# A change to a kernel

A Trainium2 kernel in raw Bass for eight cores. Each change is traced through the code before it is run; then its result is given, and at the end why.

## The inputs

The reference program's inputs, by name, type and shape, before any split over the cores:

~~~text
L0_attn_x: float32 [8, 2048, 1024]
L0_attn_Wq: float32 [1024, 1024]
L0_attn_Wk: float32 [1024, 1024]
L0_attn_Wv: float32 [1024, 1024]
L0_attn_Wo: float32 [1024, 1024]
L0_attn_Wd: float32 [1, 1024]
L0_attn_bd: float32 [1]
L0_attn_out_scale: float32 [1]
L0_ffn_kernel: float32 [1024, 1024]
L0_ffn_bias: float32 [1024]
L0_ffn_a: float32 [1024, 16]
L0_ffn_b: float32 [16, 1024]
L1_attn_W_write: float32 [1024, 1024]
L1_attn_W_read: float32 [1024, 1024]
L1_attn_decay: float32 []
L1_attn_log_alpha: float32 []
L1_ffn_W1: float32 [4096, 1024]
L1_ffn_b1: float32 [4096]
L1_ffn_W2: float32 [1024, 4096]
L1_ffn_b2: float32 [1024]
~~~

## The kernel

This version passes the check below. Parts that the changes do not touch are left out, as marked.

~~~python
import numpy as np
import ml_dtypes
import concourse.bass as bass
import concourse.mybir as mybir
from concourse.bass_utils import run_bass_kernel_spmd
F32 = mybir.dt.float32
BF16 = mybir.dt.bfloat16
FP8 = mybir.dt.float8e4
AF = mybir.ActivationFunctionType
ALU = mybir.AluOpType
AX = mybir.AxisListType
D = 1024
T = 2048
NC8 = 8
NT = 4
TS = 512
NCH = 16
DFF = 4096
NF = 32
CH = 2064
PAD = 16
NEG = -1.0e30
MAGIC = 12582912.0
EPS_LN = 1.0e-5
EPS_BN = 1.0e-5
EPS_LD = 1.0e-8
S_RX, S_CT, S_B1, S_IN = 0, 16, 80, 112
S_N = 128
class Queue:
    def __init__(self, nc, ctx, name):
        cm = nc.semaphore("s_" + name)
        self.sem = cm.__enter__()
        ctx.append(cm)
        self.count = 0
        self.prog = []
    def do(self, fn, *after):
        self.count += 1
        self.prog.append((after, fn, self.sem, 1))
        return (self.sem, self.count)
    def quiet(self, fn, *after):
        self.prog.append((after, fn, None, 0))
    def emit(self, eng):
        seen = {}
        for after, fn, sem, inc in self.prog:
            for tok in after:
                if tok is None:
                    continue
                s, v = tok
# ... lines 49 to 51 left out
            inst = fn(eng)
            if inst is not None and inc:
                inst.then_inc(sem, inc)
class Chan:
    def __init__(self, nc, ctx, name):
        cm = nc.semaphore("d_" + name)
        self.sem = cm.__enter__()
        ctx.append(cm)
        self.count = 0
    def dma(self, q, dst, src, *after, **kw):
        self.count += 16
        q.prog.append((after, lambda e: e.dma_start(dst, src, **kw), self.sem, 16))
        return (self.sem, self.count)
def build_nc():
    nc = bass.Bass("TRN2", target_bir_lowering=False)
    ctx = []
    def din(name, shape, dt=F32):
        return nc.dram_tensor(name, shape, dt, kind="ExternalInput").ap()
    x_in = din("x", [T, D])
    Wq = din("Wq", [D, D])
# ... lines 72 to 80 left out
    WrT = din("WrT", [D, D])
    W1T = din("W1T", [D, DFF])
    W2T = din("W2T", [DFF, D])
    b2_in = din("b2", [1, D])
    small_in = din("small", [128, S_N])
    tabF = din("tabF", [128, 2048])
    negT = din("negT", [128, 1024], BF16)
    ident_in = din("ident", [128, 128], BF16)
    out = nc.dram_tensor("out", [T, D], F32, kind="ExternalOutput").ap()
    res_d = nc.dram_tensor("res_d", [T, D], F32, kind="Internal").ap()
    bnc = nc.dram_tensor("bnc", [1, 16], F32, kind="Internal").ap()
    def sb(name, shape, dt):
        cm = nc.sbuf_tensor(name, shape, dt)
        h = cm.__enter__()
        ctx.append(cm)
        return h
    def chan(name):
        return Chan(nc, ctx, name)
    XN = sb("XN", [128, NC8 * CH], BF16)
    V = sb("V", [128, NCH * 1024], BF16)
    R = [sb(f"R{k}", [128, 8192], BF16) for k in range(6)]
    P = sb("P", [128, NCH * 512], BF16)
    XR = sb("XR", [128, 4096], F32)
    ident = sb("identS", [128, 128], BF16)
    MS = sb("MS", [128, 512], F32)
    CV = sb("CV", [128, 512], F32)
    b2r = sb("b2r", [128, 1024], F32)
    xnat = sb("xnat", [128, 2048], BF16)
    small = sb("smallS", [128, S_N], F32)
    col = sb("col", [128, 208], F32)
    A8 = sb("A8", [128, 1024], FP8)
    Rf = [r.ap().bitcast(F32) for r in R]
    R8 = [r.ap().bitcast(FP8) for r in R]
    PF = P.ap().bitcast(F32)
    mask = [Rf[0][:, 512 * k:512 * k + 512] for k in range(3)]
    Bc = Rf[0][:, 1536:2048]
    DT = Rf[0][:, 2048:2560]
    b0r = Rf[0][:, 2560:3584]
    NG = R[0][:, 7168:7680]
    A8b = sb("A8b", [128, 1024], FP8)
    A8s = [A8[:, :], A8b[:, :]]
    wdr = PF[:, 0:1024]
    wdj = P[:, 6144:7168]
# ... lines 124 to 127 left out
    slot4 += [Rf[4][:, 1024 * k:1024 * k + 1024] for k in range(4)]
    rbuf = [slot4[c % 6] for c in range(NCH)]
    st_slot = [slot4[6], slot4[7], Rf[1][:, 2048:3072], Rf[1][:, 3072:4096]]
    pb = []
    for k in range(8):
        cm = nc.psum_tensor(f"pb{k}", [128, 512], F32)
# ... lines 134 to 140 left out
    sp = Queue(nc, ctx, "sp")
    ncol = [0]
    def cols(n=1):
        a = ncol[0]
        ncol[0] += n
        assert ncol[0] <= 208
        return col[:, a:a + n]
# ... lines 148 to 162 left out
    thr, nthr = cols(2), cols(2)
    eg, gam, lg, alp = cols(), cols(), cols(), cols()
    rx = cols(16)
    osc = small[:, S_IN + 1:S_IN + 2]
    ldb_t = cols(16)
    def ps_ring():
        freed = [None] * 8
        nxt = [0]
        def take():
            b = nxt[0]
            nxt[0] = (b + 1) % 8
            return b
        return freed, take
    freed, take = ps_ring()
    def group(b, pairs, osl=None):
        n = len(pairs)
        tok = None
        for k, pr in enumerate(pairs):
            lhs, rhs = pr[0], pr[1]
            toks = list(pr[2:])
            if k == 0:
                toks += [freed[b]]
            o = pb[b][:, :] if osl is None else pb[b][:, 0:osl]
            fn = (lambda t, o=o, lhs=lhs, rhs=rhs, f=(k == 0), l=(k == n - 1):
                  t.matmul(o, lhs, rhs, start=f, stop=l))
            if k == n - 1:
                tok = pe.do(fn, *toks)
            else:
                pe.quiet(fn, *toks)
        return tok
    def xn(dc, t0, n):
        a = dc * CH + PAD + t0
        return XN[:, a:a + n]
    def xkey(dc, i):
        a = dc * CH + PAD - 1 + 128 * i
        return XN[:, a:a + 128]
    ch_c = [chan(f"c{k}") for k in range(9)]
    t_small = ch_c[0].dma(act, small[:, :], small_in)
    t_ident = ch_c[1].dma(act, ident[:, :], ident_in)
    dve.quiet(lambda v: v.memset(c_eps, EPS_LN))
    dve.quiet(lambda v: v.memset(c_eld, EPS_LD))
    t_cst = dve.do(lambda v: v.memset(c_mh, -0.5))
    t_z = None
    for dc in range(NC8):
        t_z = dve.do(lambda v, dc=dc: v.memset(XN[:, dc * CH:dc * CH + PAD], 0.0))
    def rows(w, k, n=1):
        if n == 1:
            return bass.AP(w.tensor, k * 128 * D, [[D, 128], [1, D]])
        return bass.AP(w.tensor, k * 128 * D, [[D, 128], [128 * D, n], [1, D]])
    ch_v = [chan(f"wv{k}") for k in range(8)]
    ch_o = [chan(f"wo{k}") for k in range(8)]
    t_v, t_o = [], []
    for k in range(8):
        t_v.append(ch_v[k].dma(pool, R[0][:, k * 1024:(k + 1) * 1024], rows(Wv, k)))
        t_o.append(ch_o[k].dma(pool, R[1][:, k * 1024:(k + 1) * 1024], rows(WoT, k)))
    xr = [XR[:, 1024 * k:1024 * k + 1024] for k in range(4)]
    xna = [xnat[:, 0:1024], xnat[:, 1024:2048]]
    ch_x = [chan(f"x{k}") for k in range(4)]
    ch_ys = [chan(f"ys{k}") for k in range(6)]
    xr_free = [None] * 4
    nat_free = [()] * 2
    st_free = [None] * 2
    seq = [0]
    def ln_stats(buf, *after):
        n = seq[0]
        seq[0] += 1
        a, b = n % 2, n % 3
        ta = dve.do(lambda v: v.bn_stats(st[a][:, 0:6], buf[:, 0:512]), st_free[a], after[0])
        tb = dve.do(lambda v: v.bn_stats(st[a][:, 6:12], buf[:, 512:1024]), after[-1])
        tc = dve.do(lambda v: v.bn_aggr(mv[b], st[a]), ta, tb)
        st_free[a] = tc
        td = act.do(lambda s: s.activation(lnv[b], mv[b][:, 1:2], AF.Ln, bias=c_eps), tc, t_cst)
        te = act.do(lambda s: s.activation(rs[b], lnv[b], AF.Exp, scale=-0.5), td)
        return n, b, tc, te
    def ln_norm(h, buf):
        n, b, tc, te = h
        o = xna[n % 2]
        tok = dve.do(lambda v: v.tensor_scalar(o, buf, mv[b][:, 0:1], rs[b], ALU.subtract, ALU.mult),
                     te, *nat_free[n % 2])
        return tok
    def ln_turn(h, tok):
        n = h[0]
        o = xna[n % 2]
        b = take()
        t = None
        for dc in range(NC8):
            fn = (lambda p, dc=dc: p.transpose(pbB[b][:, dc * 128:(dc + 1) * 128],
                                               o[:, dc * 128:(dc + 1) * 128], ident[:, :]))
            if dc == 0:
                pe.quiet(fn, tok, freed[b], t_ident)
            elif dc < 7:
                pe.quiet(fn)
            else:
                t = pe.do(fn)
        nat_free[n % 2] = (t,)
        return b, t
    XN3 = XN.ap().rearrange("p (a c) -> p a c", a=NC8)
    def ln_land(bt, c, eng):
        b, t = bt
        tok = eng.do(lambda v: (v.copy if eng is act else v.tensor_copy)(
            XN3[:, :, PAD + 128 * c:PAD + 128 * c + 128],
            pbB[b].rearrange("p (a c) -> p a c", a=NC8)), t, t_z)
        freed[b] = tok
        return tok
    Wvo = R[2]
    def ev_act_scale(o, b, scale, tok, *after):
        t = act.do(lambda s: s.activation(o, pb[b][:, :], AF.Copy, scale=scale), tok, *after)
        freed[b] = t
        return t
    def ev_act(o, b, tok, *after, n=512):
        t = act.do(lambda s: s.copy(o, pb[b][:, 0:n]), tok, *after)
        freed[b] = t
        return t
    banks = [take() for _ in range(8)]
    vo_done = [None] * 8
    for k in range(8):
        for dc in range(8):
            fn = (lambda t, k=k, dc=dc: t.matmul(
                pb[banks[dc]][:, :], R[0][:, k * 1024 + dc * 128:k * 1024 + (dc + 1) * 128],
                R[1][:, k * 1024:k * 1024 + 512], start=(k == 0), stop=(k == 7)))
            if k == 7:
# ... lines 284 to 287 left out
    for dc in range(8):
        wvo_tok[2 * dc] = ev_act_scale(Wvo[:, dc * 1024:dc * 1024 + 512], banks[dc], osc, vo_done[dc], t_small)
    def vo_second(dc):
        b = take()
        tok = group(b, [(R[0][:, k * 1024 + dc * 128:k * 1024 + (dc + 1) * 128],
                         R[1][:, k * 1024 + 512:k * 1024 + 1024]) for k in range(8)])
        wvo_tok[2 * dc + 1] = ev_act_scale(Wvo[:, dc * 1024 + 512:dc * 1024 + 1024], b, osc, tok)
        return tok
    xn_tok = [None] * NCH
# ... lines 297 to 301 left out
    def x_load(c):
        gate = t_o[6] if c == 0 else None
        x_tok[c] = ch_x[c % 4].dma(sp, xr[c % 4], bass.AP(x_in.tensor, c * 128 * D, [[D, 128], [1, D]]),
                                   xr_free[c % 4], gate)
    def ln0_a(c):
        h0[c] = ln_stats(xr[c % 4], x_tok[c])
    def ln0_b(c):
        nrm[c] = ln_norm(h0[c], xr[c % 4])
        xr_free[c % 4] = nrm[c]
        o = xna[h0[c][0] % 2]
        lgt[c] = dve.do(lambda v: v.scalar_tensor_tensor(
            wdj, o, 1.0, wdr, ALU.mult, ALU.mult, accum_out=logit[:, c:c + 1]),
            wd_tok[0], nrm[c], lgt[c - 1] if c else None)
        if c + 4 < NCH:
            x_load(c + 4)
    def ln0_c(c):
        bt = ln_turn(h0[c], nrm[c])
        nat_free[h0[c][0] % 2] += (lgt[c],)
        xn_tok[c] = ln_land(bt, c, act)
# ... lines 321 to 329 left out
    for dc in range(8):
# ... lines 331 to 346 left out
    def vproj(c, W, wt):
        for hf in range(2):
            b = take()
            prs = []
            for dc in range(NC8):
                prs.append((xn(dc, 128 * c, 128), W[:, dc * 1024 + hf * 512:dc * 1024 + hf * 512 + 512],
                            wt[2 * dc + hf]) + ((xn_tok[c],) if dc == 0 else ()))
            tok = group(b, prs)
            vtok[c][hf] = ev_act(V[:, c * 1024 + hf * 512:c * 1024 + hf * 512 + 512], b, tok)
        return tok
# ... lines 357 to 369 left out
    t1 = act.do(lambda s: s.activation(eg, small[:, S_IN + 2:S_IN + 3], AF.Exp, scale=-1.0), t_small)
    t_al = act.do(lambda s: s.activation(alp, small[:, S_IN + 3:S_IN + 4], AF.Exp))
    t1 = dve.do(lambda v: v.tensor_scalar_add(gam, eg, 1.0), t1)
    t1 = dve.do(lambda v: v.reciprocal(gam, gam), t1)
    t_lg = act.do(lambda s: s.activation(lg, gam, AF.Ln), t1)
    t_rx = act.do(lambda s: s.activation(rx, small[:, S_RX:S_RX + 16], AF.Exp, scale=lg), t_lg)
    t1 = dve.do(lambda v: v.tensor_scalar(ldt, logit, small[:, S_IN:S_IN + 1], None, ALU.add), lgt[15])
    t1 = act.do(lambda s: s.activation(ldt, ldt, AF.Exp, scale=-1.0), t1)
    t1 = dve.do(lambda v: v.tensor_scalar_add(ldt, ldt, 1.0), t1)
    t1 = dve.do(lambda v: v.reciprocal(ldt, ldt), t1)
# ... lines 380 to 382 left out
    def ldb(j, i):
        return ldb_c[j][:, i:i + 1]
# ... lines 385 to 389 left out
    for dc in range(8):
        for hf in range(2):
            b = take()
            t_wm = group(b, [(R[3][:, k * 1024 + dc * 128:k * 1024 + (dc + 1) * 128],
                              R[4][:, k * 1024 + hf * 512:k * 1024 + hf * 512 + 512],
                              t_ww[k // 4], t_wr[k // 4]) for k in range(8)])
            wp_tok[2 * dc + hf] = ev_act_scale(
                Wp[:, dc * 1024 + hf * 512:dc * 1024 + hf * 512 + 512], b, alp, t_wm, t_al, *nrm[12:])
    G = R[5]
    g_tok = [None] * 16
    t_gm = None
    for dc in range(8):
        for hf in range(2):
            b = take()
            t_gm = group(b, [(R[0][:, k * 1024 + dc * 128:k * 1024 + (dc + 1) * 128],
                              R[1][:, k * 1024 + hf * 512:k * 1024 + hf * 512 + 512],
                              t_q[k // 4], t_k[k // 4]) for k in range(8)])
            g_tok[2 * dc + hf] = ev_act_scale(
                G[:, dc * 1024 + hf * 512:dc * 1024 + hf * 512 + 512], b, 1.0 / 32.0, t_gm)
    kqf = [Rf[3][:, 0:2048], Rf[3][:, 2048:4096], Rf[4][:, 0:2048], Rf[4][:, 2048:4096]]
    ch_kn = [chan(f"kn{k}") for k in range(4)]
    ch_t = [chan(f"t{k}") for k in range(3)]
    ngm = A8.ap().bitcast(BF16)
    t_b2 = ch_c[3].dma(sp, b2r[:, :], bass.AP(b2_in.tensor, 0, [[0, 128], [1, D]]))
    t_m1 = ch_c[6].dma(sp, MS[:, :], tabF[:, 1024:1536])
    t_c1 = ch_c[7].dma(sp, CV[:, :], tabF[:, 1536:2048])
    t_n1 = ch_c[8].dma(sp, ngm, negT[:, 512:1024])
    t_kn = []
    for k in range(4):
        t_kn.append(ch_kn[k].dma(sp, kqf[k], rows(kern, 2 * k, 2), t_wm))
    t_tab = ch_t[0].dma(sp, Rf[0][:, 1536:2560], tabF[:, 0:1024], t_gm)
    t_ng = ch_t[1].dma(sp, NG, negT[:, 0:512])
    t_b0 = ch_t[2].dma(sp, b0r, bass.AP(b0_in.tensor, 0, [[0, 128], [1, D]]))
    for k in range(4):
        t1 = dve.do(lambda v, k=k: v.reduce_max(wmx[:, k:k + 1], kqf[k], axis=AX.X,
                                                apply_absolute_value=True), t_kn[k])
    t1 = dve.do(lambda v: v.reduce_max(wmx[:, 4:5], wmx[:, 0:4], axis=AX.X), t1)
    t1 = pool.do(lambda g: g.tensor_reduce(wmr[0:1, :], wmx[:, 4:5], axis=AX.C, op=ALU.max), t1)
    ch_bn = chan("bn")
    t1 = ch_bn.dma(pool, bnc[0:1, 0:1], wmr[0:1, :], t1)
    t1 = ch_bn.dma(pool, wmr, bass.AP(bnc.tensor, 0, [[0, 128], [1, 1]]), t1)
    t1 = dve.do(lambda v: v.tensor_scalar_mul(s0, wmr, 1.0 / 7.0), t1)
    t_r0 = dve.do(lambda v: v.reciprocal(r0, s0), t1)
    t_kq = []
    for k in range(4):
        t1 = dve.do(lambda v, k=k: v.tensor_scalar(kqf[k], kqf[k], r0, MAGIC, ALU.mult, ALU.add), t_r0)
        t_kq.append(dve.do(lambda v, k=k: v.tensor_scalar(kqf[k], kqf[k], -MAGIC, s0, ALU.add, ALU.mult), t1))
    Wf = R[2]
    wf_tok = [None] * 16
    def lora(dc, hf):
        b = take()
        tok = pe.do(lambda t: t.matmul(pb[b][:, :], aTs[:, dc * 128:(dc + 1) * 128],
                                       bms[:, hf * 512:hf * 512 + 512], start=True, stop=True),
                    t_a, t_b, freed[b])
        nat_free[0] = nat_free[1] = (tok,)
        src = kqf[dc // 2][:, (dc % 2) * 1024 + hf * 512:(dc % 2) * 1024 + hf * 512 + 512]
        t = dve.do(lambda v: v.tensor_tensor(Wf[:, dc * 1024 + hf * 512:dc * 1024 + hf * 512 + 512],
                                             pb[b][:, :], src, ALU.add), tok, t_kq[dc // 2], t_vp)
        freed[b] = t
        wf_tok[2 * dc + hf] = t
    gt = [None] * 8
    def gproj(j):
        for ec in range(8):
            b = take()
            prs = [(G[:, dc * 1024 + ec * 128:dc * 1024 + (ec + 1) * 128], xn(dc, TS * j, TS),
                    g_tok[2 * dc + ec // 4]) for dc in range(8)]
            prs[0] = prs[0] + tuple(xn_tok[4 * j:4 * j + 4])
            tok = group(b, prs)
            gt[ec] = ev_act(g_sb[:, ec * 512:(ec + 1) * 512], b, tok, t_gm)
            yield ec, tok
    ch_st = [chan(f"st{k}") for k in range(4)]
    st_used = [None] * 4
    st_n = [0]
    st_land = [None] * 64
    def stat_load(u):
        k = u % 4
        if u < 32:
            dc, q = divmod(u, 4)
            src = bass.AP(W1T.tensor, 128 * dc * DFF + q * 1024, [[DFF, 128], [1, 1024]])
        else:
            src = rows(W2T, u - 32)
        fr = st_used[k] if u >= 4 else wf_tok[15]
        st_land[u] = ch_st[k].dma(sp, st_slot[k], src, fr)
    def stat_unit(n=1):
        for _ in range(n):
            u = st_n[0]
            if u >= 64:
                return
            st_n[0] += 1
            k = u % 4
            st_used[k] = act.do(lambda s, k=k, u=u: s.activation(
                st_slot[k], st_slot[k], AF.Abs, accum_out=wsum[:, u:u + 1]), st_land[u], t_ldb[2])
            if u + 4 < 64:
                stat_load(u + 4)
    t_thr = [None]
    ch_bt = chan("bt")
    def thr_sums():
        dve.quiet(lambda v: v.reduce_sum(gs[:, 0:1], wsum[:, 0:32], axis=AX.X), st_used[3])
        tb = dve.do(lambda v: v.reduce_sum(gs[:, 1:2], wsum[:, 32:64], axis=AX.X))
        t1 = pool.do(lambda g: g.tensor_reduce(gsr[0:1, :], gs, axis=AX.C, op=ALU.add), tb)
        t1 = ch_bt.dma(sp, bnc[0:1, 2:4], gsr[0:1, :], t1)
        t_thr[0] = ch_bt.dma(sp, gsr, bass.AP(bnc.tensor, 2, [[0, 128], [1, 2]]), t1)
    def thr_scale():
        t1 = pool.do(lambda g: g.tensor_scalar(gsr, gsr, 1.0 / (DFF * D), EPS_BN, ALU.mult, ALU.add), t_thr[0])
        pool.quiet(lambda g: g.tensor_scalar(thr, gsr, 0.5, None, ALU.mult), t1)
        t_thr[0] = pool.do(lambda g: g.tensor_scalar(nthr, gsr, -0.5, None, ALU.mult))
    mk_free = [None] * 3
    mk_tok = {}
    p_tok = [None] * NCH
    sgrp = [(j, i) for j in range(NT) for i in range(4 * j, NCH)]
    def mask_make(n):
        if n >= len(sgrp):
            return
        j, i = sgrp[n]
        k = i - 4 * j
        m = n % 3
        if k < 4:
            w = 128 * (k + 1)
            u0 = 384 - 128 * k
            t1 = dve.do(lambda v: v.scalar_tensor_tensor(
                mask[m][:, 0:w], DT[:, u0:u0 + w], ld[:, i:i + 1], NG[:, u0:u0 + w], ALU.mult, ALU.add),
                t_ld, t_tab, t_ng, mk_free[m])
            mk_tok[n] = act.do(lambda s: s.activation(mask[m][:, 0:w], mask[m][:, 0:w], AF.Exp), t1)
        else:
            mk_tok[n] = act.do(lambda s: s.activation(
                mask[m], Bc, AF.Exp, bias=ldb(j, i), scale=ld[:, i:i + 1]), t_ldb[j], t_tab, mk_free[m])
    def scores0(j):
        for i in range(4 * j, NCH):
            n = sgrp.index((j, i))
            k = i - 4 * j
            w = 128 * (k + 1) if k < 4 else 512
            m = n % 3
            b = take()
            tok = group(b, [(xn(ec, 128 * i, 128), g_sb[:, ec * 512:ec * 512 + w], gt[ec], xn_tok[i])
                            for ec in range(8)], osl=w)
            mask_make(n + 2)
            t3 = dve.do(lambda v, i=i, b=b, m=m, w=w: v.tensor_tensor(
                P[:, i * 512:i * 512 + w], pb[b][:, 0:w], mask[m][:, 0:w], ALU.mult), tok, mk_tok[n])
            mk_free[m] = t3
            freed[b] = t3
            p_tok[i] = t3
            yield k
    xb_tok = [None] * NCH
    xl_tok = [None] * NCH
    y_tok = [None] * NCH
    b2_tok = [None] * NCH
    ch_xp = [chan(f"xp{k}") for k in range(6)]
    def resid_load(c):
        fr = wf_tok[15] if c < 6 else y_tok[c - 6]
        xl_tok[c] = ch_xp[c % 6].dma(pool, rbuf[c], bass.AP(x_in.tensor, c * 128 * D, [[D, 128], [1, D]]), fr)
    def resid_bias(c):
        xb_tok[c] = pool.do(lambda g: g.tensor_add(rbuf[c], rbuf[c], b0r), xl_tok[c], t_b0)
    ln1_open = []
    def out0(c):
        bs = [take(), take()]
        m = c % 4
        n_s = NCH - c
        seqs = []
        for hf in range(2):
            for d in range(8):
                seqs.append((hf, xn(d, 128 * c, 128), Wf[:, d * 1024 + hf * 512:d * 1024 + hf * 512 + 512],
                             (wf_tok[2 * d + hf],)))
            for i in range(c, NCH):
                seqs.append((hf, P[:, i * 512 + 128 * m:i * 512 + 128 * m + 128],
                             V[:, i * 1024 + hf * 512:i * 1024 + hf * 512 + 512], (p_tok[i], vtok[i][hf])))
        tot = 8 + n_s
        cnt = [0, 0]
        toks = [None, None]
        for hf, lhs, rhs, af in seqs:
            f, l = cnt[hf] == 0, cnt[hf] == tot - 1
            cnt[hf] += 1
            af = af + ((freed[bs[hf]],) if f else ())
            fn = (lambda t, hf=hf, lhs=lhs, rhs=rhs, f=f, l=l:
                  t.matmul(pb[bs[hf]][:, :], lhs, rhs, start=f, stop=l))
            if l:
                toks[hf] = pe.do(fn, *af)
            else:
                pe.quiet(fn, *af)
        buf = rbuf[c]
        te = []
        for hf in range(2):
            t = dve.do(lambda v, hf=hf: v.tensor_tensor(
                buf[:, hf * 512:hf * 512 + 512], pb[bs[hf]][:, :], buf[:, hf * 512:hf * 512 + 512], ALU.add),
                toks[hf], xb_tok[c])
            freed[bs[hf]] = t
            te.append(t)
        h = ln_stats(buf, te[0], te[1])
        b = h[1]
        ta = dve.do(lambda v: v.tensor_scalar_add(r1[b], rs[b], 1.0), h[3])
        tb = dve.do(lambda v: v.tensor_scalar(nm[b], mv[b][:, 0:1], rs[b], -1.0, ALU.mult, ALU.mult))
        tn = ln_norm(h, buf)
        tr = act.do(lambda s: s.activation(buf, buf, AF.Identity, bias=nm[b], scale=r1[b]), tn, tb)
        b2_tok[c] = pool.do(lambda g: g.tensor_add(buf, buf, b2r[:, :]), tr, t_b2)
        ln1_open.append((c, h, tn))
        return toks[1]
    def turn1():
        c, h, tn = ln1_open.pop(0)
        bt = ln_turn(h, tn)
        xn_tok[c] = ln_land(bt, c, act if c == 15 else dve)
    def scores1(j):
        for i in range(4 * j + 4):
            k = i - 4 * j
            off = 128 * k if k > 0 else 0
            n = TS - off
            b = take()
            prs = [(xkey(ec, i), xn(ec, TS * j + off, n)) for ec in range(8)]
            prs[0] = prs[0] + (xn_tok[i], t_z) + tuple(xn_tok[4 * j:4 * j + 4])
            tok = group(b, prs, osl=n)
            a = i * 512
            if k >= 0:
                t = dve.do(lambda v, b=b, a=a, off=off, n=n: v.tensor_tensor(
                    P[:, a + off:a + 512], pb[b][:, 0:n], MS[:, 0:n], ALU.mult), tok, t_ms)
            else:
                t = dve.do(lambda v, b=b, a=a, k=k: v.scalar_tensor_tensor(
                    P[:, a:a + 512], pb[b][:, :], rx[:, -k - 1:-k], CV[:, :], ALU.mult, ALU.mult),
                    tok, t_rx, t_cv)
            freed[b] = t
            p_tok[i] = t
            yield i
    def pv1(c):
        m = c % 4
        buf = rbuf[c]
        for hf in range(2):
            b = take()
            tok = group(b, [(P[:, i * 512 + 128 * m:i * 512 + 128 * m + 128],
                             V[:, i * 1024 + hf * 512:i * 1024 + hf * 512 + 512], p_tok[i], vtok[i][hf])
                            for i in range(c + 1)])
            t = dve.do(lambda v, hf=hf, b=b: v.tensor_tensor(
                buf[:, hf * 512:hf * 512 + 512], pb[b][:, :], buf[:, hf * 512:hf * 512 + 512], ALU.add),
                tok, b2_tok[c])
            freed[b] = t
        y_tok[c] = ch_ys[c % 6].dma(pool, bass.AP(res_d.tensor, c * 128 * D, [[D, 128], [1, D]]), buf, t)
    xrs = [XR[:, 1024 * k:1024 * k + 1024] for k in range(4)]
    stage = st_slot + xrs
    ch_g = [chan(f"g{k}") for k in range(8)]
    stage_free = [None] * 8
    order = [0, 1, 2, 3] * 8 + [0, 1, 4, 5, 6, 7] * 6
    q_n = [0]
    q_a = [None, None]
    w1_tok = [None] * 4
    w2_tok = [None] * NF
    def w1q(fb, dc, f0, n):
        a = (fb % 2) * 8192 + dc * 1024 + f0
        return R8[5 if fb < 2 else 2][:, a:a + n]
    def w2q(fc, c0, n):
        a = (fc % 16) * 1024 + c0
        return R8[fc // 16][:, a:a + n]
    def quant_unit(*after):
        u = q_n[0]
        if u >= 64:
            return
        q_n[0] += 1
        s = order[u]
        if u < 32:
            fb, dc = divmod(u, 8)
            src = bass.AP(W1T.tensor, 128 * dc * DFF + fb * 1024, [[DFF, 128], [1, 1024]])
            dst = w1q(fb, dc, 0, 1024)
            e = 0
        else:
            fc = u - 32
            src = rows(W2T, fc)
            dst = w2q(fc, 0, 1024)
            e = 1
        t = ch_g[s].dma(sp, stage[s], src, stage_free[s])
        a = u % 2
        ta = dve.do(lambda v: v.tensor_scalar(A8s[a], stage[s], nthr[:, e:e + 1], None, ALU.is_lt, saturate=False),
                    t, q_a[a], t_thr[0])
        return (u, s, a, e, dst, ta)
    def quant_land(hq, *after):
        u, s, a, e, dst, ta = hq
        tb = dve.do(lambda v: v.scalar_tensor_tensor(
            dst, stage[s], thr[:, e:e + 1], A8s[a], ALU.is_gt, ALU.subtract, saturate=False), ta, *after)
        q_a[a] = tb
        stage_free[s] = tb
        if u < 32:
            w1_tok[u // 8] = tb
        else:
            w2_tok[u - 32] = tb
    q_open = []
    def quant(n, *after):
        for _ in range(n):
            hq = quant_unit()
            if hq is not None:
                q_open.append(hq)
            while len(q_open) > (1 if hq is not None else 0):
                quant_land(q_open.pop(0), *after)
    t_o0 = [None] * NCH
    mask_make(0)
    mask_make(1)
    for ec, t_g in gproj(0):
        pass
    t1 = dve.do(lambda v: v.scalar_tensor_tensor(MS[:, :], MS[:, :], lg, ngm, ALU.mult, ALU.add),
                t_lg, t_m1, t_n1)
    t_ms = act.do(lambda s: s.activation(MS[:, :], MS[:, :], AF.Exp), t1)
    t_cv = act.do(lambda s: s.activation(CV[:, :], CV[:, :], AF.Exp, scale=lg), t_c1)
    for j in range(NT):
        for k in scores0(j):
            if j == 0 and 6 <= k < 14:
                lora(k - 6, 0)
                lora(k - 6, 1)
            if j > 0 and k % 2 == 1:
                stat_unit()
        if j == 0:
# ... lines 693 to 695 left out
                resid_load(c)
            for c in range(4):
                resid_bias(c)
        for m in range(4):
            c = 4 * j + m
            t_o0[c] = out0(c)
            if m > 0:
                turn1()
            if m == 0 and j > 0 and j < 3:
                resid_load(c + 4)
                resid_load(c + 5)
            if m == 2 and j < 3:
                resid_bias(4 * j + 4)
                resid_bias(4 * j + 5)
            stat_unit(3)
            if c == 9:
                thr_sums()
        if j + 1 < NT:
            for ec, t_g in gproj(j + 1):
                if ec % 2 == 1:
                    stat_unit()
            turn1()
        if j == 2:
            thr_scale()
            for k in range(4):
                stage_free[k] = st_used[k]
        t_v1 = None
        for m in range(4):
            if j == 3 and m == 2:
                turn1()
            t_v1 = vproj(4 * j + m, Wp, wp_tok)
            stat_unit()
            if j == 2:
                quant(1, t_g)
            if j == 3:
                quant(1 + m // 2, t_o0[15])
        for i in scores1(j):
            if i % 2 == 1:
                stat_unit()
                if j == 2:
                    quant(1, t_g)
                if j == 3:
                    for k in range(4):
                        stage_free[4 + k] = stage_free[4 + k] or t_v1
                    quant(1, t_o0[15])
        for m in range(4):
            c = 4 * j + m
            pv1(c)
            stat_unit()
            if j == 2:
                quant(1, t_g)
            if j == 3:
                quant(3, t_o0[15])
            if m in (1, 2) and j < 3:
                resid_load(c + 5)
            if m == 3 and j < 3:
                resid_bias(4 * j + 6)
                resid_bias(4 * j + 7)
    def hid(fc):
        return V[:, fc * 512:fc * 512 + 512]
    h_tok = [None] * NF
    def ffn1(j, fc):
        fb, f0 = fc // 8, (fc % 8) * 128
        b = take()
        prs = [(w1q(fb, dc, f0, 128), xn(dc, TS * j, TS)) for dc in range(8)]
        prs[0] = prs[0] + (w1_tok[fb],)
        tok = group(b, prs)
        t = act.do(lambda s: s.activation(hid(fc), pb[b][:, :], AF.Relu,
                                          bias=small[:, S_B1 + fc:S_B1 + fc + 1]), tok)
        freed[b] = t
        h_tok[fc] = t
    r_tok = [None] * NCH
    ch_out = [[chan(f"out{k}{h}") for h in range(2)] for k in range(6)]
    ch_yl = [chan(f"yl{k}") for k in range(6)]
    out_tok = [()] * NCH
    def res_load(c):
        fr = out_tok[c - 6] if c >= 6 else y_tok[10:]
        r_tok[c] = ch_yl[c % 6].dma(sp, rbuf[c], bass.AP(res_d.tensor, c * 128 * D, [[D, 128], [1, D]]),
                                    y_tok[c], *fr)
    def store(c, hf, tok):
        out_tok[c] += (ch_out[c % 6][hf].dma(
            sp, bass.AP(out.tensor, c * 128 * D + 512 * hf, [[D, 128], [1, 512]]),
            rbuf[c][:, 512 * hf:512 * hf + 512], tok),)
    def out1(c):
        m = c % 4
        buf = rbuf[c]
        for hf in range(2):
            b = take()
            tok = group(b, [(hid(fc)[:, 128 * m:128 * m + 128], w2q(fc, hf * 512, 512),
                             h_tok[fc], w2_tok[fc]) for fc in range(NF)])
            t = dve.do(lambda v, hf=hf, b=b: v.tensor_tensor(
                buf[:, hf * 512:hf * 512 + 512], pb[b][:, :], buf[:, hf * 512:hf * 512 + 512], ALU.add),
                tok, r_tok[c])
            freed[b] = t
            store(c, hf, t)
        return tok
    XR8 = XR.ap().bitcast(FP8)
    w2lo = R8[0].rearrange("p (a c) -> p a c", a=16)
    w2hi = R8[1].rearrange("p (a c) -> p a c", a=16)
    def halves(q):
        f = slice(4 * q, 4 * q + 4)
        return {"11": w2lo[:, f, 0:512], "12": w2lo[:, f, 512:1024],
                "21": w2hi[:, f, 0:512], "22": w2hi[:, f, 512:1024]}
    sums = {"12+22": XR8[:, 0:8192], "21+11": XR8[:, 8192:16384], "11-22": R8[4][:, 8192:16384]}
    s_tok = {}
    def w2_sum(name, q, *after):
        h = halves(q)
        if name in sums:
            dst = sums[name].rearrange("p (a c) -> p a c", a=16)[:, 4 * q:4 * q + 4, :]
        else:
            dst = h["12" if name == "11+12" else "21"]
        a, op, b = h[name[0:2]], name[2], h[name[3:5]]
        s_tok[name, q] = dve.do(lambda v: v.tensor_tensor(
            dst, a, b, ALU.add if op == "+" else ALU.subtract, saturate=False), w2_tok[31], *after)
    def w2_blk(name, f):
        if name in sums:
            return sums[name][:, f * 512:f * 512 + 512], s_tok[name, f // 4]
        if name == "11":
            return w2q(f, 0, 512), None
        if name == "11+12":
            return w2q(f, 512, 512), s_tok[name, f // 4]
        if name == "22":
            return w2q(16 + f, 512, 512), None
        return w2q(16 + f, 0, 512), s_tok[name, f // 4]
    Hv = V.ap().rearrange("p (a c) -> p a c", a=NF)
    dbuf = {"5": P[:, 0:2048], "2": P[:, 2048:4096], "1": P[:, 4096:6144], "6": P[:, 6144:8192],
            "7": xnat[:, :]}
    d_free = {k: None for k in dbuf}
    d_tok = {}
    def diff(k, m):
        t1, t2 = slice(128 * m, 128 * m + 128), slice(128 * m + 128, 128 * m + 256)
        lo, hi = slice(0, 16), slice(16, 32)
        x, y = {"5": ((lo, t1), (hi, t1)), "2": ((lo, t2), (hi, t2)), "1": ((lo, t1), (hi, t2)),
                "6": ((lo, t2), (lo, t1)), "7": ((hi, t1), (hi, t2))}[k]
        dst = dbuf[k].rearrange("p (a c) -> p a c", a=16)
        d_tok[k] = dve.do(lambda v: v.tensor_tensor(dst, Hv[:, x[0], x[1]], Hv[:, y[0], y[1]], ALU.subtract),
                          h_tok[15] if k == "6" else h_tok[31], d_free[k])
    def pair(c):
        m = c % 4
        r = {"11": rbuf[c][:, 0:512], "12": rbuf[c][:, 512:1024],
             "21": rbuf[c + 1][:, 0:512], "22": rbuf[c + 1][:, 512:1024]}
        done = {"11": r_tok[c], "12": r_tok[c], "21": r_tok[c + 1], "22": r_tok[c + 1]}
        def product(k, name):
            prs = []
            for f in range(16):
                blk, bt = w2_blk(name, f)
                if k == "3":
                    prs.append((hid(f)[:, 128 * m:128 * m + 128], blk, h_tok[f], bt))
                elif k == "4":
                    prs.append((hid(16 + f)[:, 128 * m + 128:128 * m + 256], blk, h_tok[16 + f], bt))
                else:
                    prs.append((dbuf[k][:, f * 128:f * 128 + 128], blk, d_tok[k], bt))
            b = take()
            tok = group(b, prs)
            if k in dbuf:
                d_free[k] = tok
            return b, tok
        def gather(bt, *parts):
            b, tok = bt
            for blk, op in parts:
                done[blk] = dve.do(lambda v, blk=blk, op=op: v.tensor_tensor(
                    r[blk], r[blk] if op == ALU.subtract else pb[b][:, :],
                    pb[b][:, :] if op == ALU.subtract else r[blk], op), tok, done[blk])
            freed[b] = done[parts[-1][0]]
        add, sub = ALU.add, ALU.subtract
        if m == 0:
            for k in "52167":
                diff(k, m)
        gather(product("3", "12+22"), ("12", add), ("22", add))
        gather(product("4", "21+11"), ("21", add), ("11", add))
        gather(product("5", "22"), ("11", add), ("12", sub))
        store(c, 1, done["12"])
        if m == 0:
            diff("5", 2)
        gather(product("2", "11"), ("21", add), ("22", sub))
        store(c + 1, 0, done["21"])
        if m == 0:
            diff("2", 2)
        gather(product("1", "11-22"), ("11", add), ("22", add))
        if m == 0:
            diff("1", 2)
        gather(product("6", "11+12"), ("22", add))
        store(c + 1, 1, done["22"])
        if m == 0:
            diff("6", 2)
        gather(product("7", "21+22"), ("11", add))
        store(c, 0, done["11"])
        if m == 0:
            diff("7", 2)
    first3 = [(n, q) for n in ("12+22", "21+11", "11-22") for q in range(4)]
    t_f2 = None
    for j in range(NT):
        for fc in range(NF):
            ffn1(j, fc)
            if j == 0 and fc == 0:
                quant(25)
                for c in range(6):
                    res_load(c)
            if j == 1 and fc == 0:
                for n in ("11+12", "21+22"):
                    for q in range(4):
                        w2_sum(n, q, t_f2, s_tok["12+22", q], s_tok["21+11", q])
        if j == 0:
            for m in range(4):
                t_f2 = out1(m)
                for n, q in first3[3 * m:3 * m + 3]:
                    w2_sum(n, q)
                res_load(m + 6)
        else:
            for u in range(2):
                c = 4 * j + 2 * u
                pair(c)
                for k in range(2):
                    if c + k + 6 < NCH:
                        res_load(c + k + 6)
    sp.prog.append((tuple(t for o in out_tok[10:] for t in o), lambda e: None, None, 0))
    with nc.Block() as blk:
        @blk.tensor
        def _(t):
            pe.emit(t)
        @blk.vector
        def _(v):
            dve.emit(v)
        @blk.scalar
        def _(s):
            act.emit(s)
        @blk.gpsimd
        def _(g):
            pool.emit(g)
        @blk.sync
        def _(s):
            sp.emit(s)
    for cm in reversed(ctx):
        cm.__exit__(None, None, None)
# ... lines 930 to 955 left out
    def c(x):
        return np.ascontiguousarray(np.asarray(x, dtype=f))
# ... lines 958 to 993 left out
~~~

## The check

Each version is built for the chip and then run in the instruction-level simulator with its race detector on. The run must end, and the outputs must be finite and agree with the reference within bounds. A version can fail by a data race, a semaphore race, a deadlock, NaN or inf, wrong values, a read of memory that it has not written, or a refusal by the build. The simulator fills memory that was never written with NaN and refuses most reads of bytes that still belong to an earlier tile.

## Change 1, to the kernel above

~~~diff
--- before.py
+++ after.py
@@ -62,6 +62,10 @@
         self.count += 16
         q.prog.append((after, lambda e: e.dma_start(dst, src, **kw), self.sem, 16))
         return (self.sem, self.count)
+    def turn(self, q, dst, src, *after):
+        self.count += 16
+        q.prog.append((after, lambda e: e.dma_start_transpose(dst, src), self.sem, 16))
+        return (self.sem, self.count)
 def build_nc():
     nc = bass.Bass("TRN2", target_bir_lowering=False)
     ctx = []
@@ -102,8 +106,8 @@
     P = sb("P", [128, NCH * 512], BF16)
     XR = sb("XR", [128, 4096], F32)
     ident = sb("identS", [128, 128], BF16)
-    MS = sb("MS", [128, 512], F32)
-    CV = sb("CV", [128, 512], F32)
+    MC = sb("MC", [128, 1024], F32)
+    MS, CV = MC[:, 0:512], MC[:, 512:1024]
     b2r = sb("b2r", [128, 1024], F32)
     xnat = sb("xnat", [128, 2048], BF16)
     small = sb("smallS", [128, S_N], F32)
@@ -219,6 +223,7 @@
     xna = [xnat[:, 0:1024], xnat[:, 1024:2048]]
     ch_x = [chan(f"x{k}") for k in range(4)]
     ch_ys = [chan(f"ys{k}") for k in range(6)]
+    ch_yt = [chan(f"yt{k}") for k in range(6)]
     xr_free = [None] * 4
     nat_free = [()] * 2
     st_free = [None] * 2
@@ -264,6 +269,11 @@
             pbB[b].rearrange("p (a c) -> p a c", a=NC8)), t, t_z)
         freed[b] = tok
         return tok
+    ch_tr = [chan(f"tr{k}") for k in range(2)]
+    def ln_turn_dma(h, tok, c):
+        a = h[0] % 2
+        xn_tok[c] = ch_tr[a].turn(sp, XN3[:, :, PAD + 128 * c:PAD + 128 * c + 128], xna[a], tok)
+        nat_free[a] = (xn_tok[c],)
     Wvo = R[2]
     def ev_act_scale(o, b, scale, tok, *after):
         t = act.do(lambda s: s.activation(o, pb[b][:, :], AF.Copy, scale=scale), tok, *after)
@@ -411,8 +421,8 @@
     ch_t = [chan(f"t{k}") for k in range(3)]
     ngm = A8.ap().bitcast(BF16)
     t_b2 = ch_c[3].dma(sp, b2r[:, :], bass.AP(b2_in.tensor, 0, [[0, 128], [1, D]]))
-    t_m1 = ch_c[6].dma(sp, MS[:, :], tabF[:, 1024:1536])
-    t_c1 = ch_c[7].dma(sp, CV[:, :], tabF[:, 1536:2048])
+    t_m1 = ch_c[6].dma(sp, MS, tabF[:, 1024:1536])
+    t_c1 = ch_c[7].dma(sp, CV, tabF[:, 1536:2048])
     t_n1 = ch_c[8].dma(sp, ngm, negT[:, 512:1024])
     t_kn = []
     for k in range(4):
@@ -539,7 +549,6 @@
         xl_tok[c] = ch_xp[c % 6].dma(pool, rbuf[c], bass.AP(x_in.tensor, c * 128 * D, [[D, 128], [1, D]]), fr)
     def resid_bias(c):
         xb_tok[c] = pool.do(lambda g: g.tensor_add(rbuf[c], rbuf[c], b0r), xl_tok[c], t_b0)
-    ln1_open = []
     def out0(c):
         bs = [take(), take()]
         m = c % 4
@@ -580,12 +589,8 @@
         tn = ln_norm(h, buf)
         tr = act.do(lambda s: s.activation(buf, buf, AF.Identity, bias=nm[b], scale=r1[b]), tn, tb)
         b2_tok[c] = pool.do(lambda g: g.tensor_add(buf, buf, b2r[:, :]), tr, t_b2)
-        ln1_open.append((c, h, tn))
+        ln_turn_dma(h, tn, c)
         return toks[1]
-    def turn1():
-        c, h, tn = ln1_open.pop(0)
-        bt = ln_turn(h, tn)
-        xn_tok[c] = ln_land(bt, c, act if c == 15 else dve)
     def scores1(j):
         for i in range(4 * j + 4):
             k = i - 4 * j
@@ -598,10 +603,10 @@
             a = i * 512
             if k >= 0:
                 t = dve.do(lambda v, b=b, a=a, off=off, n=n: v.tensor_tensor(
-                    P[:, a + off:a + 512], pb[b][:, 0:n], MS[:, 0:n], ALU.mult), tok, t_ms)
+                    P[:, a + off:a + 512], pb[b][:, 0:n], MC[:, 0:n], ALU.mult), tok, t_ms)
             else:
                 t = dve.do(lambda v, b=b, a=a, k=k: v.scalar_tensor_tensor(
-                    P[:, a:a + 512], pb[b][:, :], rx[:, -k - 1:-k], CV[:, :], ALU.mult, ALU.mult),
+                    P[:, a:a + 512], pb[b][:, :], rx[:, -k - 1:-k], CV, ALU.mult, ALU.mult),
                     tok, t_rx, t_cv)
             freed[b] = t
             p_tok[i] = t
@@ -618,12 +623,14 @@
                 buf[:, hf * 512:hf * 512 + 512], pb[b][:, :], buf[:, hf * 512:hf * 512 + 512], ALU.add),
                 tok, b2_tok[c])
             freed[b] = t
-        y_tok[c] = ch_ys[c % 6].dma(pool, bass.AP(res_d.tensor, c * 128 * D, [[D, 128], [1, D]]), buf, t)
+        ch, q = (ch_ys, pool) if c < 8 else (ch_yt, sp)
+        y_tok[c] = ch[c % 6].dma(q, bass.AP(res_d.tensor, c * 128 * D, [[D, 128], [1, D]]), buf, t)
     xrs = [XR[:, 1024 * k:1024 * k + 1024] for k in range(4)]
-    stage = st_slot + xrs
-    ch_g = [chan(f"g{k}") for k in range(8)]
-    stage_free = [None] * 8
-    order = [0, 1, 2, 3] * 8 + [0, 1, 4, 5, 6, 7] * 6
+    stage = st_slot + xrs + [MC[:, :], b2r[:, :]]
+    ch_g = [chan(f"g{k}") for k in range(10)]
+    stage_free = [None] * 10
+    order = [0, 1, 2, 3] * 6 + [4, 5, 6, 7, 0, 1, 2, 3] * 3 + [5, 7, 1, 8, 9] * 3 + [5]
+    w2_order = [h + 4 * q + i for q in range(4) for h in (0, 16) for i in range(4)]
     q_n = [0]
     q_a = [None, None]
     w1_tok = [None] * 4
@@ -634,54 +641,71 @@
     def w2q(fc, c0, n):
         a = (fc % 16) * 1024 + c0
         return R8[fc // 16][:, a:a + n]
-    def quant_unit(*after):
+    q_ld = [0]
+    q_tok = {}
+    q_user = [None] * 10
+    q_done = {}
+    def quant_load(limit):
+        while q_ld[0] < min(limit, 64):
+            u = q_ld[0]
+            s = order[u]
+            if stage_free[s] is None or (q_user[s] is not None and q_user[s] not in q_done):
+                return
+            if u < 32:
+                fb, dc = divmod(u, 8)
+                src = bass.AP(W1T.tensor, 128 * dc * DFF + fb * 1024, [[DFF, 128], [1, 1024]])
+            else:
+                src = rows(W2T, w2_order[u - 32])
+            q_tok[u] = ch_g[s].dma(sp, stage[s], src, *stage_free[s])
+            q_user[s] = u
+            q_ld[0] += 1
+    def quant_low():
         u = q_n[0]
-        if u >= 64:
-            return
         q_n[0] += 1
-        s = order[u]
+        quant_load(u + 1)
+        a = u % 2
+        e = u // 32
+        src = stage[order[u]]
+        if u < 20:
+            q_low[u] = dve.do(lambda v: v.tensor_scalar(
+                A8s[a], src, nthr[:, e:e + 1], None, ALU.is_lt, saturate=False), q_tok[u], q_a[a], t_thr[0])
+        else:
+            q_low[u] = pool.do(lambda g: g.tensor_scalar(
+                xna[a], src, nthr[:, e:e + 1], None, ALU.is_lt), q_tok[u], q_a[a], xn_tok[15])
+    q_low = {}
+    def quant_land(u, *after):
+        a, e, s = u % 2, u // 32, order[u]
         if u < 32:
             fb, dc = divmod(u, 8)
-            src = bass.AP(W1T.tensor, 128 * dc * DFF + fb * 1024, [[DFF, 128], [1, 1024]])
             dst = w1q(fb, dc, 0, 1024)
-            e = 0
         else:
-            fc = u - 32
-            src = rows(W2T, fc)
-            dst = w2q(fc, 0, 1024)
-            e = 1
-        t = ch_g[s].dma(sp, stage[s], src, stage_free[s])
-        a = u % 2
-        ta = dve.do(lambda v: v.tensor_scalar(A8s[a], stage[s], nthr[:, e:e + 1], None, ALU.is_lt, saturate=False),
-                    t, q_a[a], t_thr[0])
-        return (u, s, a, e, dst, ta)
-    def quant_land(hq, *after):
-        u, s, a, e, dst, ta = hq
-        tb = dve.do(lambda v: v.scalar_tensor_tensor(
-            dst, stage[s], thr[:, e:e + 1], A8s[a], ALU.is_gt, ALU.subtract, saturate=False), ta, *after)
-        q_a[a] = tb
-        stage_free[s] = tb
+            dst = w2q(w2_order[u - 32], 0, 1024)
+        t = dve.do(lambda v: v.scalar_tensor_tensor(
+            dst, stage[s], thr[:, e:e + 1], A8s[a] if u < 20 else xna[a], ALU.is_gt, ALU.subtract, saturate=False), q_low[u], *after)
+        q_done[u] = q_a[a] = t
+        stage_free[s] = (t,)
         if u < 32:
-            w1_tok[u // 8] = tb
+            w1_tok[u // 8] = t
         else:
-            w2_tok[u - 32] = tb
+            w2_tok[w2_order[u - 32]] = t
     q_open = []
     def quant(n, *after):
         for _ in range(n):
-            hq = quant_unit()
-            if hq is not None:
-                q_open.append(hq)
-            while len(q_open) > (1 if hq is not None else 0):
+            if q_n[0] < 64:
+                q_open.append(q_n[0])
+                quant_low()
+            while len(q_open) > (1 if q_n[0] < 64 else 0):
                 quant_land(q_open.pop(0), *after)
+            quant_load(q_n[0] + 6)
     t_o0 = [None] * NCH
     mask_make(0)
     mask_make(1)
     for ec, t_g in gproj(0):
         pass
-    t1 = dve.do(lambda v: v.scalar_tensor_tensor(MS[:, :], MS[:, :], lg, ngm, ALU.mult, ALU.add),
+    t1 = dve.do(lambda v: v.scalar_tensor_tensor(MS, MS, lg, ngm, ALU.mult, ALU.add),
                 t_lg, t_m1, t_n1)
-    t_ms = act.do(lambda s: s.activation(MS[:, :], MS[:, :], AF.Exp), t1)
-    t_cv = act.do(lambda s: s.activation(CV[:, :], CV[:, :], AF.Exp, scale=lg), t_c1)
+    t_ms = act.do(lambda s: s.activation(MS, MS, AF.Exp), t1)
+    t_cv = act.do(lambda s: s.activation(CV, CV, AF.Exp, scale=lg), t_c1)
     for j in range(NT):
         for k in scores0(j):
             if j == 0 and 6 <= k < 14:
@@ -699,8 +723,6 @@
         for m in range(4):
             c = 4 * j + m
             t_o0[c] = out0(c)
-            if m > 0:
-                turn1()
             if m == 0 and j > 0 and j < 3:
                 resid_load(c + 4)
                 resid_load(c + 5)
@@ -714,38 +736,36 @@
             for ec, t_g in gproj(j + 1):
                 if ec % 2 == 1:
                     stat_unit()
-            turn1()
         if j == 2:
             thr_scale()
             for k in range(4):
-                stage_free[k] = st_used[k]
+                stage_free[k] = (st_used[k],)
         t_v1 = None
         for m in range(4):
-            if j == 3 and m == 2:
-                turn1()
             t_v1 = vproj(4 * j + m, Wp, wp_tok)
             stat_unit()
             if j == 2:
                 quant(1, t_g)
             if j == 3:
-                quant(1 + m // 2, t_o0[15])
+                quant(2, t_o0[15])
         for i in scores1(j):
             if i % 2 == 1:
                 stat_unit()
                 if j == 2:
                     quant(1, t_g)
                 if j == 3:
-                    for k in range(4):
-                        stage_free[4 + k] = stage_free[4 + k] or t_v1
+                    for k in range(4, 8):
+                        stage_free[k] = stage_free[k] or (t_v1,)
                     quant(1, t_o0[15])
         for m in range(4):
             c = 4 * j + m
             pv1(c)
             stat_unit()
             if j == 2:
-                quant(1, t_g)
+                quant(1 + m // 2, t_g)
             if j == 3:
-                quant(3, t_o0[15])
+                stage_free[8], stage_free[9] = (p_tok[15],), (b2_tok[15],)
+                quant(3 + m // 2, t_o0[15])
             if m in (1, 2) and j < 3:
                 resid_load(c + 5)
             if m == 3 and j < 3:
@@ -776,19 +796,6 @@
         out_tok[c] += (ch_out[c % 6][hf].dma(
             sp, bass.AP(out.tensor, c * 128 * D + 512 * hf, [[D, 128], [1, 512]]),
             rbuf[c][:, 512 * hf:512 * hf + 512], tok),)
-    def out1(c):
-        m = c % 4
-        buf = rbuf[c]
-        for hf in range(2):
-            b = take()
-            tok = group(b, [(hid(fc)[:, 128 * m:128 * m + 128], w2q(fc, hf * 512, 512),
-                             h_tok[fc], w2_tok[fc]) for fc in range(NF)])
-            t = dve.do(lambda v, hf=hf, b=b: v.tensor_tensor(
-                buf[:, hf * 512:hf * 512 + 512], pb[b][:, :], buf[:, hf * 512:hf * 512 + 512], ALU.add),
-                tok, r_tok[c])
-            freed[b] = t
-            store(c, hf, t)
-        return tok
     XR8 = XR.ap().bitcast(FP8)
     w2lo = R8[0].rearrange("p (a c) -> p a c", a=16)
     w2hi = R8[1].rearrange("p (a c) -> p a c", a=16)
@@ -805,17 +812,17 @@
         else:
             dst = h["12" if name == "11+12" else "21"]
         a, op, b = h[name[0:2]], name[2], h[name[3:5]]
-        s_tok[name, q] = dve.do(lambda v: v.tensor_tensor(
-            dst, a, b, ALU.add if op == "+" else ALU.subtract, saturate=False), w2_tok[31], *after)
+        s_tok[name, q] = (dve if name in sums else pool).do(lambda v: v.tensor_tensor(
+            dst, a, b, ALU.add if op == "+" else ALU.subtract, saturate=False), q_done[47 if q < 2 and name[2] == "+" else 63], *after)
     def w2_blk(name, f):
         if name in sums:
             return sums[name][:, f * 512:f * 512 + 512], s_tok[name, f // 4]
         if name == "11":
-            return w2q(f, 0, 512), None
+            return w2q(f, 0, 512), w2_tok[f]
         if name == "11+12":
             return w2q(f, 512, 512), s_tok[name, f // 4]
         if name == "22":
-            return w2q(16 + f, 512, 512), None
+            return w2q(16 + f, 512, 512), w2_tok[16 + f]
         return w2q(16 + f, 0, 512), s_tok[name, f // 4]
     Hv = V.ap().rearrange("p (a c) -> p a c", a=NF)
     dbuf = {"5": P[:, 0:2048], "2": P[:, 2048:4096], "1": P[:, 4096:6144], "6": P[:, 6144:8192],
@@ -861,6 +868,9 @@
         if m == 0:
             for k in "52167":
                 diff(k, m)
+                if c == 0 and k == "2":
+                    for q in range(4):
+                        w2_sum("11-22", q)
         gather(product("3", "12+22"), ("12", add), ("22", add))
         gather(product("4", "21+11"), ("21", add), ("11", add))
         gather(product("5", "22"), ("11", add), ("12", sub))
@@ -882,32 +892,31 @@
         store(c, 0, done["11"])
         if m == 0:
             diff("7", 2)
-    first3 = [(n, q) for n in ("12+22", "21+11", "11-22") for q in range(4)]
-    t_f2 = None
     for j in range(NT):
         for fc in range(NF):
             ffn1(j, fc)
             if j == 0 and fc == 0:
-                quant(25)
                 for c in range(6):
                     res_load(c)
-            if j == 1 and fc == 0:
+                quant(3)
+                for q in range(2):
+                    w2_sum("12+22", q)
+                    w2_sum("21+11", q)
+                quant(15)
+                for q in range(2, 4):
+                    w2_sum("12+22", q)
+                for q in range(2, 4):
+                    w2_sum("21+11", q)
                 for n in ("11+12", "21+22"):
                     for q in range(4):
-                        w2_sum(n, q, t_f2, s_tok["12+22", q], s_tok["21+11", q])
-        if j == 0:
-            for m in range(4):
-                t_f2 = out1(m)
-                for n, q in first3[3 * m:3 * m + 3]:
-                    w2_sum(n, q)
-                res_load(m + 6)
-        else:
-            for u in range(2):
-                c = 4 * j + 2 * u
-                pair(c)
-                for k in range(2):
-                    if c + k + 6 < NCH:
-                        res_load(c + k + 6)
+                        w2_sum(n, q, s_tok["12+22", q], s_tok["21+11", q])
+                d_free["7"] = q_done[63]
+        for u in range(2):
+            c = 4 * j + 2 * u
+            pair(c)
+            for k in range(2):
+                if c + k + 6 < NCH:
+                    res_load(c + k + 6)
     sp.prog.append((tuple(t for o in out_tok[10:] for t in o), lambda e: None, None, 0))
     with nc.Block() as blk:
         @blk.tensor
~~~

### Trace

1. The hunks, in order.
 - `Chan.turn`: adds a DMA transpose that increments by 16.
 - `MS` and `CV` become halves of `MC` [128,1024] F32, with the same bytes in total.
 - `ch_yt` (6) and `ch_tr` (2) add semaphores. `ln_turn_dma` replaces the PE transpose, the PSUM bank and the landing copy of layer 1. `turn1` and `ln1_open` go.
 - `pv1` stores c >= 8 from SP.
 - `stage` grows to 10 buffers, with a new `order`, `w2_order`, prefetching `quant_load`, and `quant_low` on Pool into `xna` from u=20.
 - The `quant` counts and the `stage_free` tuples change.
 - `out1` goes. `pair` serves j=0, `w2_sum` waits on `q_done`, and two of the sums move to Pool.

2. Is the transpose legal? The source `xna[a]` is bf16 [128,1024] and the destination is [128,8,128] in SBUF. Its row starts are at (dc·2064+16+128c)·2 bytes; 4128, 32 and 256 are all multiples of 32. The Trainium skill's DMA page asks for 2-byte data, 16-multiple partitions, 32-byte alignment, an SBUF destination and HWDGE, all met here. All transposes go out on SP, so there is one stream. The 3-D output form should be out[p,a,t] = in[t,128a+p], the layout the old copy made.

3. Does the DMA overwrite old XN columns that PE still reads? `turn(c)` waits for `tn`, which follows `te[0]`, `te[1]`, and those wait for `toks[0]`, `toks[1]` of `out0(c)`. PE's earlier `scores0(j)`, `gproj(j)` and layer-0 `vproj` reads precede those. Later `scores0(j+1)` starts at chunk 4j+4. `scores1` waits on `xn_tok` for its chunks, and `xkey`'s extra column belongs to chunk i-1, waited on one group earlier. Ordered.

4. Do two transposes share a semaphore in flight? `turn(c+2)` waits for `tn(c+2)`, which waits for `nat_free[a]` = `xn_tok[c]`. Each `ch_tr` therefore has at most one in flight. `ch_yt`: c=8 and c=14 share index 2, and the load into `rbuf[14]` waited on `y_tok[8]`. Closed.

5. Unit counts. j=2: 4 in vproj, 6 in scores1, then 1+1+2+2, which makes 16 (u 0..15). These write `R8[5]` only, behind `t_g`. j=3: 8 in vproj gives 24, 8 in scores1 gives 32, 3+3+4+4 gives 46. Then `quant(3)` gives 49 and `quant(15)` gives 64. `order` has 24+24+15+1 = 64 entries. u=16 onward lands with `t_o0[15]`, when Wf is dead.

6. Can `q_tok[u]` be missing? At `quant_low(u)` lands up to u-2 exist. The shortest reuse distance is 4 at first and 5 at the end (5,7,1,8,9). u=24 needs stage 4, which is set just before its `quant`. Stages 8 and 9 are first loaded at u=51 and 52; the limit q_n+6 reaches 52 only at the last call of m=3, after the last reset. Every key exists.

7. Do stages 8 and 9 overwrite live tables? `MC` is last read by the DVE multiply of `p_tok[15]`; `b2r` by Pool's `b2_tok[15]`. Both are waited on.

8. Stages 2 and 3 are bytes 8192..16383 of R[1], the home of fc 24..31. Their last use is u=46 and 47; fc 24 lands at u=52 and fc 28 at u=60. Land 52 waits on low 52, which waits on land 50, and DVE's count covers the earlier lands. Closed.

9. The early sums. After `quant(3)` lands reach 47, so fc 0..7 and 16..23 are in. "12+22" q 0,1 writes XR8 bytes 0..4095 (stage 4, last u=40); "21+11" q 0,1 writes 8192..12287 (stage 6, last u=42). Stages 5 and 7, still in use, belong to q 2,3, which wait for `q_done[63]`. "11-22" writes stages 0 and 1 after `q_done[63]`. The Pool sums write only the "12" and "21" blocks after both readers' `s_tok`. Closed.

10. `pair` at j=0: `diff` writes P after `h_tok[31]` or `h_tok[15]`, behind PE's `pv1(15)`. "7" waits for `q_done[63]`, so Pool's writes to xnat are over. `res_load(6)` follows both stores of c=0. Fine.

11. Deadlock? Every token is made before its use in program order and each queue keeps that order, so no cycle forms.

12. Who still reads `xna` when Pool first writes it? u=20 has a=0 and writes `xna[0]` with waits `q_tok[20], q_a[0], xn_tok[15]`. Layer 1's sequence numbers are 16+c: c=15 gives n=31, `xna[1]`, `ch_tr[1]`; c=14 gives n=30, `xna[0]`, `ch_tr[0]`. The last reader of `xna[0]` is thus `turn(14)`, whose completion is `xn_tok[14]`, on another semaphore than the one awaited.

13. Does another path carry `xn_tok[14]` to Pool? `q_a[0]` is land 18 on DVE, emitted in m=1 before `vproj(14)`, waiting on low 18 and `t_o0[15]`. `q_tok[20]` waits on land 16. `tn(15)` waited for `xn_tok[13]`. `out0(15)` on PE needs no `xn_tok[14]`. PE first waits for it in `vproj(14)`, whose evictions go to ACT, and Pool waits on neither before low 20. No semaphore path exists.

14. Does queue order help? `turn(14)` and `turn(15)` both go out on SP with the same shape. The Trainium skill's DMA page says a later descriptor's completion means an earlier one on the same engine and queue has finished reading, which would in practice cover this; it also says that completion is not FIFO per issuing engine and that the completion semaphore is the ordering an author has. The kernel elsewhere names each DMA token (`y_tok[10:]`, all of `out_tok[10:]`). A detector that goes by semaphores sees a DMA read and a Pool write of `xna[0]` unordered. For u=21, `xna[1]` is correctly covered.

15. Weighing: layout, counts and stage reuse hold. The open place is low 20 against `turn(14)`; in time they lie far apart, so values should be right, but the ordering is only implied by the queue. The forecast is a reported data race, with a pass if the detector credits order on one DMA queue.

Verdict before the run: it fails with a data race (chance of passing: 42 in 100).

### Result

The version passed the check.

## Why change 1 passed

A near version failed with a data race:

~~~text
RaceCondition: Single-core race (core 0)
WRITE(XR) without proper synchronization with prior op READ(XR) which is DVE instruction #477, but this WRITE is only synchronized with DVE instructions through #475.
Prior Instruction I-6259 : DVE TensorScalarPtr out=[dt.float8e4@R1_set+15360:[[16384, 128], [1, 1024]]] in=[dt.float32@XR_set+1024:[[4096, 128], [1, 1024]], dt.float32@col_set+106:[[208, 128], [1, 1]], dt.bfloat16@xnat_set+1024:[[2048, 128], [1, 1024]]] op0=AluOpType.is_gt reverse0=False op1=AluOpType.subtract reverse1=False apply_transpose=False is_tensor_scalar_addr=False is_scalar_tensor_tensor=True is_tensor_tensor_scan=False negate_second_output=False  update:S[s_dve]++1
[cut]
~~~

From that version to this one:

~~~diff
--- before.py
+++ after.py
@@ -814,5 +814,5 @@
         a, op, b = h[name[0:2]], name[2], h[name[3:5]]
         s_tok[name, q] = (dve if name in sums else pool).do(lambda v: v.tensor_tensor(
-            dst, a, b, ALU.add if op == "+" else ALU.subtract, saturate=False), w2_tok[16 + 4 * q + 3], *after)
+            dst, a, b, ALU.add if op == "+" else ALU.subtract, saturate=False), q_done[47 if q < 2 and name[2] == "+" else 63], *after)
     def w2_blk(name, f):
         if name in sums:
~~~

The tightest reuse is `XR`, which holds stages 4 to 7 and then the sums. `order` ends in 5, so unit 63 reads stage 5, bytes 4096 to 8191 of `XR8`. "12+22" with q=2 overwrites bytes 4096 to 6143 of it, and q=3 the rest. The passing line waits on `q_done[47 if q < 2 and name[2] == "+" else 63]`, the very land that reads it.

The near version waited on `w2_tok[16 + 4 * q + 3]`, for q=2 `w2_tok[27]`, land 55. That covers the sum's inputs but not its destination. The message fits: the prior read takes `XR_set+1024` (stage 5) and writes `R1_set+15360` (block 31), so #477 is land 63. #475 is then land 61, known to DVE because low 63 waits on `q_a[1]`. The unnamed write is "12+22", q=2: after land 63 only q=2 and q=3 of that sum write stage 5, and q=3 waited on `w2_tok[31]`, which is land 63 itself.

The deciding rule comes from the message: issue order on DVE does not count as synchronization. The skill's VectorE page likewise denies that DRAIN makes a same-engine read-after-write safe; this case is write-after-read.

For q<2, land 47 is later than the last reads of stages 4 and 6, units 40 and 42.

The reuse of `xna[0]` also passed: both transposes use SP, and low 20 waits on `xn_tok[15]`.

On a chip. No chip run of this version is shown, and a pass in the simulator leaves that open.

The trace in hindsight. The forecast drawn from step 14 in step 15 went wrong; the facts in step 14 hold. Step 14 found `turn(14)` and `turn(15)` on SP with the same shape, and cited the DMA page: when a later descriptor completes, an earlier one on that engine and queue has finished reading. The hazard in step 12 is exactly a DMA read followed by a Pool write, so that rule closes it. Step 15 instead took as the likelier case, unchecked, that the detector would credit only a semaphore path from `xn_tok[14]`. `q_tok[u], q_a[a], xn_tok[15]` waits on the later transpose of the same stream, and both have source `xna[a]` and an `XN3` slice of the same form. That the checker credits this order is likely; no message states it.

The warning about completion that is not FIFO concerns transfers on different numbers of engines and unfinished writes; neither applies to this read.

Step 9 reached the real risk and closed it with `q_done[63]`. Step 11 asserts the absence of deadlock in one line without walking the cross-queue waits, though the pass agrees with it.

To carry over. When sums are written into retired staging buffers, check that the wait covers the last reader of the destination, not only the producers of the inputs. For a source buffer reused after two like transposes on one HWDGE queue, a wait on the later one's completion also covers the earlier read: the DMA page orders the read.
